# A change to a kernel

A Trainium2 kernel in Tile. Each change is traced through the code before it is run; then its result is given, and at the end why.

## The inputs

From the reference program:

~~~python
kernel_name = 'mk_perceiver_d2_seqx_r2_9aad09'
~~~

The reference program's inputs, by name, type and shape:

~~~text
x: float32 [16, 64, 512]
ctx_512: float32 [16, 1601, 256]
L0_xattn_Wq: float32 [512, 512]
L0_xattn_bq: float32 [512]
L0_xattn_Wk: float32 [256, 512]
L0_xattn_bk: float32 [512]
L0_xattn_Wv: float32 [256, 512]
L0_xattn_bv: float32 [512]
L0_xattn_Wo: float32 [512, 512]
L0_xattn_bo: float32 [512]
L0_attn_W_logA: float32 [16, 1, 32]
L0_attn_b_logA: float32 [16, 1]
L0_attn_W_XBC: float32 [16, 160, 32]
L0_attn_b_XBC: float32 [16, 160]
L0_attn_W_gate: float32 [16, 32, 32]
L0_attn_b_gate: float32 [16, 32]
L0_attn_W_out: float32 [512, 512]
L0_attn_b_out: float32 [512]
L0_ffn_router_w: float32 [16, 512]
L0_ffn_router_b: float32 [16]
L0_ffn_w1: float32 [2048, 512]
L0_ffn_b1: float32 [2048]
L0_ffn_w2: float32 [512, 2048]
L0_ffn_b2: float32 [512]
L1_xattn_Wq: float32 [512, 512]
L1_xattn_bq: float32 [512]
L1_xattn_Wk: float32 [256, 512]
L1_xattn_bk: float32 [512]
L1_xattn_Wv: float32 [256, 512]
L1_xattn_bv: float32 [512]
L1_attn_Wq: float32 [512, 64]
L1_attn_Wk: float32 [512, 64]
L1_attn_Wv: float32 [512, 512]
L1_ffn_w_gate: float32 [1536, 512]
L1_ffn_w_up: float32 [1536, 512]
L1_ffn_w_down: float32 [512, 1536]
~~~

## The kernel

This version passes the check below.

~~~python
import math
from contextlib import ExitStack
import concourse.bass as bass
import concourse.tile as tile
from concourse import bass_isa, mybir
from concourse._compat import with_exitstack
from concourse.masks import make_identity
F32 = mybir.dt.float32
AF = mybir.ActivationFunctionType
ALU = mybir.AluOpType
AX = mybir.AxisListType
PSUM = bass.MemoryType.PSUM
P = 128
B, LQ, D = 16, 64, 512
NT = B * LQ
G = NT // P
LK, CD = 1601, 256
KC = (LK + P - 1) // P
KQ = ((0, 401), (401, 400), (801, 400), (1201, 400))
KB = ((0, 512), (512, 512), (1024, 512), (1536, 65))
NBLK, TOPK = 16, 4
FI = 1536
FC = FI // P
LN_EPS = 1e-5
NEG = -1.0e30
RND = 12582912.0
QMAX = 32767.0
C_BQ0, C_BK0, C_BB, C_BC, C_BG, C_B1, C_BQ1, C_BK1, NCOL = 0, 4, 8, 16, 24, 28, 44, 48, 52
R_BV0, R_BO0, R_BX, R_BOUT, R_B2, R_BV1, R_BA, R_RB, NROW = (
    0, 512, 1024, 1536, 2048, 2560, 3072, 3088, 3104)
def nkeys(c):
    return min(P, LK - c * P)
@with_exitstack
def perceiver_kernel(ctx: ExitStack, tc: tile.TileContext, x_d, ctxT_d, ctx_d, cols_d, rows_d,
                     wq0_d, wkv0_d, wo0_d, wm_d, wout_d, rw_d, w1_d, w2_d, wq1_d, wkv1_d,
                     wqk_d, wv2_d, wgate_d, wup_d, wdown_d, out_d):
    nc = tc.nc
    v, s, pe, gp = nc.vector, nc.scalar, nc.tensor, nc.gpsimd
    def pool(stack, name, bufs=1, side="left", **kw):
        return stack.enter_context(
            tc.tile_pool(name=name, bufs=bufs, side=side, reuse_waits="tile", **kw))
    def mm(out, lhsT, rhs, start=True, stop=True):
        pe.matmul(out, lhsT=lhsT, rhs=rhs, start=start, stop=stop)
    turn = [0]
    def evac(out, in_):
        turn[0] += 1
        if turn[0] % 2:
            v.tensor_copy(out, in_)
        else:
            s.copy(out, in_)
    const = pool(ctx, "const")
    small = pool(ctx, "small", bufs=4)
    x = const.tile([P, G, D], F32, name="x", tag="x")
    for g in range(G):
        nc.sync.dma_start(out=x[:, g, :], in_=x_d[g * P:(g + 1) * P, :])
    cols = const.tile([P, NCOL], F32, name="cols", tag="cols")
    nc.sync.dma_start(out=cols, in_=cols_d)
    ident = const.tile([P, P], F32, name="ident", tag="ident")
    make_identity(nc, ident)
    eps = const.tile([P, 1], F32, name="eps", tag="eps")
    gp.memset(eps, LN_EPS)
    def col(at, n=1):
        return cols[:, at:at + n]
    early = ctx.enter_context(ExitStack())
    wpool = pool(early, "wpool", bufs=4, side="right")
    rpool = pool(early, "rpool", side="right")
    def load_w(name, src):
        n = src.shape[1]
        t = wpool.tile([P, n], F32, name=name, tag="w", padded_shape=[P, 2080])
        nc.sync.dma_start(out=t, in_=src)
        return t
    wq0 = load_w("wq0", wq0_d).rearrange("p (c e) -> p c e", c=4)
    wkv0 = load_w("wkv0", wkv0_d).rearrange("p (k c e) -> p k c e", k=2, c=2)
    rows = rpool.tile([P, NROW], F32, name="rows", tag="rows")
    gp.dma_start(out=rows, in_=rows_d.partition_broadcast(P))
    def row(at, n=D):
        return rows[:, at:at + n]
    def ln_transposed(xnT, xn_pool, ps_pool, seen=None):
        st = xn_pool.tile([P, G, 6], F32, name="st", tag="st", bufs=1)
        mv = xn_pool.tile([P, G, 2], F32, name="mv", tag="mv", bufs=1)
        rstd = xn_pool.tile([P, G], F32, name="rstd", tag="rstd", bufs=1)
        for g in range(G):
            v.bn_stats(st[:, g, :], x[:, g, :])
            v.bn_aggr(mv[:, g, :], st[:, g, :])
        s.activation(rstd, mv[:, :, 1], AF.Sqrt, bias=eps)
        v.reciprocal(rstd, rstd)
        for g in range(G):
            xn = xn_pool.tile([P, D], F32, name="xn", tag="xn")
            v.tensor_scalar(xn, x[:, g, :], mv[:, g, 0:1], rstd[:, g:g + 1],
                            ALU.subtract, ALU.mult)
            ps = ps_pool.tile([P, 4, P], F32, name="ps", tag="mm")
            for c in range(4):
                pe.transpose(ps[:, c, :], xn[:, c * P:(c + 1) * P], ident)
            s.copy(xnT[:, :, g * P:(g + 1) * P], ps)
            if seen is not None:
                seen(g, ps)
    def add_rows(at):
        for g in range(G):
            gp.tensor_tensor(x[:, g, :], x[:, g, :], row(at), ALU.add)
    with ExitStack() as st1:
        ctxp = pool(st1, "ctxp", bufs=2)
        qop = pool(st1, "qop")
        qo = qop.tile([P, 4, NT], F32, name="qo", tag="qo")
        qbd = [qop.tile([P, 4, P], F32, name=f"qbd{i}", tag=f"qbd{i}") for i in range(2)]
        for t in qbd:
            gp.memset(t, 0.0)
        ctxT = {}
        def load_ctx(b):
            ctxT[b] = ctxp.tile([P, 2, LK], F32, name="ctxT", tag="ctxT")
            nc.sync.dma_start(out=ctxT[b], in_=ctxT_d[b].rearrange("(c p) k -> p c k", p=P))
        load_ctx(0)
        load_ctx(1)
        with ExitStack() as stq:
            xtp = pool(stq, "xtp0")
            xnp = pool(stq, "xnp0", bufs=3)
            psq = pool(stq, "psq0", bufs=4, space=PSUM)
            xnT = xtp.tile([P, 4, NT], F32, name="xnT", tag="xnT")
            ln_transposed(xnT, xnp, psq)
            for h in range(2):
                for e in range(4):
                    ps = psq.tile([P, 512], F32, name="ps", tag="mm")
                    for c in range(4):
                        mm(ps, wq0[:, c, e * P:(e + 1) * P], xnT[:, c, h * 512:(h + 1) * 512],
                           c == 0, c == 3)
                    v.tensor_scalar(qo[:, e, h * 512:(h + 1) * 512], ps, col(C_BQ0 + e),
                                    1.0 / math.sqrt(32), ALU.add, ALU.mult)
        add_rows(R_BO0)
        wo0 = load_w("wo0", wo0_d).rearrange("p (c e) -> p c e", c=4)
        ktp = pool(st1, "ktp", bufs=2)
        vp = pool(st1, "vp", bufs=2 * KC)
        ep = pool(st1, "ep", bufs=2)
        ps_sc = pool(st1, "ps_sc", space=PSUM)
        ps_av = pool(st1, "ps_av", space=PSUM)
        ps_mm = pool(st1, "ps_mm", bufs=3, space=PSUM)
        kts, vts, avs, ons, sums = {}, {}, {}, {}, {}
        def k_proj(b, c):
            kt = kts[b, c] = ktp.tile([P, LK], F32, name="kt", tag="kt")
            for o, n in KQ:
                ps = ps_mm.tile([P, 512], F32, name="ps", tag="mm")
                for i in range(2):
                    mm(ps[:, :n], wkv0[:, 0, i, c * P:(c + 1) * P], ctxT[b][:, i, o:o + n],
                       i == 0, i == 1)
                s.activation(kt[:, o:o + n], ps[:, :n], AF.Identity, bias=col(C_BK0 + c))
        def v_proj(b, k):
            n = nkeys(k)
            t = vts[b, k] = vp.tile([P, D], F32, name="vt", tag="vt")
            ps = ps_mm.tile([P, 512], F32, name="ps", tag="mm")
            for i in range(2):
                mm(ps[:n, :], ctxT[b][:, i, k * P:k * P + n], wkv0[:, 1, i, :], i == 0, i == 1)
            v.tensor_tensor(t[:n, :], ps[:n, :], row(R_BV0)[:n, :], ALU.add)
        def make_qbd(b):
            for j in range(4):
                gp.tensor_copy(
                    qbd[b % 2][32 * j:32 * j + 32, :, (j % 2) * LQ:(j % 2 + 1) * LQ],
                    qo[32 * j:32 * j + 32, :, b * LQ:(b + 1) * LQ])
        def scores(b, c, p):
            if (c, p) == (0, 0):
                sums[b] = small.tile([P, 8], F32, name="sums", tag="sums")
            sc = ps_sc.tile([P, 4 * 512], F32, name="sc", tag="sc")
            for o, n in KB:
                mm(sc[:, o:o + n], qbd[b % 2][64 * p:64 * p + 64, c, :],
                   kts[b, c][64 * p:64 * p + 64, o:o + n])
            nmax = small.tile([P, 1], F32, name="nmax", tag="nmax")
            v.tensor_reduce(nmax, sc[:, :LK], AX.X, ALU.max, negate=True)
            es = ep.tile([P, LK], F32, name="es", tag="es")
            pair = 2 * c + p
            s.activation(es, sc[:, :LK], AF.Exp, bias=nmax,
                         accum_out=sums[b][:, pair:pair + 1])
            return b, pair, es
        def transposed(es, ep_, ps_):
            at = ep_.tile([P, KC, P], F32, name="at", tag="at")
            for k0 in range(0, KC, 4):
                ks = range(k0, min(k0 + 4, KC))
                ps = ps_.tile([P, 4, P], F32, name="ps", tag="mm")
                for k in ks:
                    n = nkeys(k)
                    pe.transpose(ps[:n, k - k0, :], es[:, k * P:k * P + n], ident)
                n = nkeys(ks[-1]) if len(ks) == 1 else P
                evac(at[:n, k0:k0 + len(ks), :], ps[:n, :len(ks), :])
            return at
        def attend(b, pair, es):
            at = transposed(es, ep, ps_mm)
            if pair == 0:
                avs[b] = ps_av.tile([P, 8, 64], F32, name="av", tag="av")
            for k in range(KC):
                n = nkeys(k)
                mm(avs[b][:, pair, :], at[:n, k, :], vts[b, k][:n, pair * 64:(pair + 1) * 64],
                   k == 0, k == KC - 1)
            if pair == 7:
                rs = small.tile([P, 8], F32, name="rs", tag="rs")
                v.reciprocal(rs, sums[b])
                on = ep.tile([P, 8, 32], F32, name="on", tag="on")
                for r in range(2):
                    h = slice(64 * r, 64 * r + 64)
                    v.tensor_tensor(on[h], avs[b][h, :, 32 * r:32 * r + 32],
                                    rs[h].unsqueeze(2).to_broadcast([64, 8, 32]), ALU.mult)
                ps = ps_mm.tile([P, 2, P], F32, name="ps", tag="mm")
                for pg in range(2):
                    pe.transpose(ps[:, pg, :],
                                 on[:, 4 * pg:4 * pg + 4, :].rearrange("p a d -> p (a d)"), ident)
                v.tensor_copy(qo[:, :, b * LQ:(b + 1) * LQ],
                              ps.rearrange("p a (r q) -> p (a r) q", r=2))
                if b % 2:
                    g = b // 2
                    po = ps_mm.tile([P, 512], F32, name="ps", tag="mm")
                    for i in range(4):
                        mm(po, qo[:, i, g * P:(g + 1) * P], wo0[:, i, :], i == 0, i == 3)
                    v.tensor_tensor(x[:, g, :], x[:, g, :], po, ALU.add)
        k_proj(0, 0)
        for k in range(KC):
            v_proj(0, k)
        make_qbd(0)
        pending = None
        for b in range(B):
            for c in range(4):
                if c == 3 and b + 2 < B:
                    load_ctx(b + 2)
                for p in range(2):
                    new = scores(b, c, p)
                    if pending is not None:
                        attend(*pending)
                    pending = new
                    if p == 0:
                        if c < 3:
                            k_proj(b, c + 1)
                        elif b + 1 < B:
                            k_proj(b + 1, 0)
                            make_qbd(b + 1)
                    elif b + 1 < B:
                        for k in range(KC * c // 4, KC * (c + 1) // 4):
                            v_proj(b + 1, k)
        attend(*pending)
        wm = load_w("wm", wm_d)
        wout = load_w("wout", wout_d).rearrange("p (c e) -> p c e", c=4)
    ffn0 = ctx.enter_context(ExitStack())
    w1p = pool(ffn0, "w1p", side="right")
    w1 = w1p.tile([P, 4, 2048], F32, name="w1", tag="w1")
    nc.sync.dma_start(out=w1, in_=w1_d.rearrange("p (c f) -> p c f", c=4))
    with ExitStack() as st2:
        big = pool(st2, "big2")
        tri = big.tile([P, P], F32, name="tri", tag="tri")
        mask = big.tile([P, P], F32, name="mask", tag="mask")
        ones = big.tile([P, P], F32, name="ones", tag="ones")
        gp.memset(ones, 1.0)
        for t, on_, off in ((tri, 1.0, 0.0), (mask, 0.0, NEG)):
            gp.memset(t, on_)
            gp.affine_select(out=t, in_=t, pattern=[[1, P]], compare_op=ALU.is_ge, fill=off,
                             base=0, channel_multiplier=-1)
            gp.memset(t[0:64, 64:128], off)
        wX = wm[:, 0:512].rearrange("p (c e) -> p c e", c=4)
        wB = wm[:, 512:1024].rearrange("p (c e) -> p c e", c=4)
        wC = wm[:, 1024:1536].rearrange("p (c e) -> p c e", c=4)
        wG = wm[:, 1536:2048].rearrange("p (c e) -> p c e", c=4)
        wA = wm[:, 2048:2064].rearrange("p (c e) -> p c e", c=4)
        xnT = big.tile([P, 4, NT], F32, name="xnT", tag="xnT")
        gT = big.tile([P, 4, NT], F32, name="gT", tag="gT")
        X = big.tile([P, G, D], F32, name="X", tag="X")
        la = big.tile([P, G, 16], F32, name="la", tag="la")
        cum = big.tile([P, G, 16], F32, name="cum", tag="cum")
        bcp = pool(st2, "bcp")
        tmp = pool(st2, "tmp2", bufs=2)
        ps2 = pool(st2, "ps2", bufs=2, space=PSUM)
        ln_transposed(xnT, tmp, ps2)
        add_rows(R_BOUT)
        for g in range(G):
            t = slice(g * P, (g + 1) * P)
            ps = ps2.tile([P, 512], F32, name="ps", tag="mm")
            pa = ps2.tile([P, 16], F32, name="pa", tag="pa")
            for c in range(4):
                mm(ps[:, c * P:(c + 1) * P], xnT[:, c, t], wX[:, c, :])
                mm(pa[:, 4 * c:4 * c + 4], xnT[:, c, t], wA[:, c, :])
            xb = tmp.tile([P, D], F32, name="xb", tag="xb")
            v.tensor_tensor(xb, ps, row(R_BX), ALU.add)
            s.activation(X[:, g, :], xb, AF.Silu)
            v.tensor_tensor(la[:, g, :], pa, row(R_BA, 16), ALU.add)
            pc = ps2.tile([P, 16], F32, name="pc", tag="pa")
            mm(pc, tri, la[:, g, :])
            v.tensor_copy(cum[:, g, :], pc)
        for c in range(4):
            for h in range(2):
                t = slice(h * 512, (h + 1) * 512)
                ps = ps2.tile([P, 512], F32, name="ps", tag="mm")
                mm(ps, wG[:, c, :], xnT[:, c, t])
                v.tensor_scalar(gT[:, c, t], ps, col(C_BG + c), None, ALU.add)
        for hh in range(2):
            BT = bcp.tile([P, 4, NT], F32, name="BT", tag="BT")
            CT = bcp.tile([P, 4, NT], F32, name="CT", tag="CT")
            for m in range(4):
                pair = 4 * hh + m
                r = slice(64 * (m % 2), 64 * (m % 2) + 64)
                for t_, w_, b_ in ((BT, wB, C_BB), (CT, wC, C_BC)):
                    for h in range(2):
                        t = slice(h * 512, (h + 1) * 512)
                        ps = ps2.tile([P, 512], F32, name="ps", tag="mm")
                        mm(ps, w_[r, pair // 2, :], xnT[r, pair // 2, t])
                        s.activation(t_[:, m, t], ps, AF.Silu, bias=col(b_ + pair))
            for g in range(G):
                t = slice(g * P, (g + 1) * P)
                py = ps2.tile([P, 2, P], F32, name="py", tag="pa")
                for r in range(2):
                    lah = la[:, g, 8 * hh + r:8 * hh + 8:2].unsqueeze(2).to_broadcast([P, 4, P])
                    cuh = cum[:, g, 8 * hh + r:8 * hh + 8:2].unsqueeze(2).to_broadcast([P, 4, P])
                    tri4 = tri.unsqueeze(1).to_broadcast([P, 4, P])
                    mask4 = mask.unsqueeze(1).to_broadcast([P, 4, P])
                    rt = tmp.tile([P, 4, P], F32, name="rt", tag="rt")
                    gp.tensor_tensor(rt, tri4, lah, ALU.mult)
                    pd = ps2.tile([P, 4, P], F32, name="pd", tag="mm")
                    mm(pd.rearrange("p a b -> p (a b)"), ones, rt.rearrange("p a b -> p (a b)"))
                    pg = ps2.tile([P, 4, P], F32, name="pg", tag="pg")
                    for m in range(4):
                        mm(pg[:, m, :], BT[64 * r:64 * r + 64, m, t], CT[64 * r:64 * r + 64, m, t])
                    df = tmp.tile([P, 4, P], F32, name="df", tag="df")
                    v.tensor_tensor(df, pd, cuh, ALU.subtract)
                    gp.tensor_tensor(df, df, mask4, ALU.add)
                    s.activation(df, df, AF.Exp)
                    mt = tmp.tile([P, 4, P], F32, name="mt", tag="mt")
                    v.tensor_tensor(mt, df, pg, ALU.mult)
                    for m in range(4):
                        head = 8 * hh + 2 * m + r
                        j = head % 4
                        mm(py[32 * j:32 * j + 32, m // 2, :], X[:, g, head * 32:head * 32 + 32],
                           mt[:, m, :])
                v.tensor_tensor(gT[:, 2 * hh:2 * hh + 2, t], gT[:, 2 * hh:2 * hh + 2, t], py,
                                ALU.mult)
        for g in range(G):
            po = ps2.tile([P, 512], F32, name="ps", tag="mm")
            for c in range(4):
                mm(po, gT[:, c, g * P:(g + 1) * P], wout[:, c, :], c == 0, c == 3)
            v.tensor_tensor(x[:, g, :], x[:, g, :], po, ALU.add)
    with ExitStack() as st3:
        big = pool(st3, "big3")
        rw = big.tile([P, 4, NBLK], F32, name="rw", tag="rw")
        nc.sync.dma_start(out=rw, in_=rw_d.rearrange("p (c f) -> p c f", c=4))
        w2 = big.tile([P, NBLK, D], F32, name="w2", tag="w2")
        nc.sync.dma_start(out=w2, in_=w2_d.rearrange("p (i e) -> p i e", i=NBLK))
        wq1 = load_w("wq1", wq1_d).rearrange("p (c e) -> p c e", c=4)
        wkv1 = load_w("wkv1", wkv1_d)
        before = big.tile([P, NBLK, NBLK], F32, name="before", tag="before")
        gp.memset(before, 1.0)
        gp.affine_select(out=before, in_=before, pattern=[[1, NBLK], [-1, NBLK]],
                         compare_op=ALU.is_gt, fill=0.0, base=0, channel_multiplier=0)
        sel = big.tile([NBLK, NBLK, P], F32, name="sel", tag="sel")
        gp.tensor_copy(sel, ident[0:NBLK, 0:NBLK].unsqueeze(2).to_broadcast([NBLK, NBLK, P]))
        xnT = big.tile([P, 4, NT], F32, name="xnT", tag="xnT")
        negT = big.tile([NBLK, NT], F32, name="negT", tag="negT")
        hp = pool(st3, "hp")
        tmp = pool(st3, "tmp3", bufs=2)
        ps3 = pool(st3, "ps3", bufs=6, space=PSUM)
        psr = pool(st3, "psr", bufs=2, space=PSUM)
        ln_transposed(xnT, tmp, ps3)
        add_rows(R_B2)
        lg = tmp.tile([P, G, NBLK], F32, name="lg", tag="lg", bufs=1)
        for g in range(G):
            pr = psr.tile([P, P], F32, name="pr", tag="pr")
            for c in range(4):
                mm(pr[:, :NBLK], xnT[:, c, g * P:(g + 1) * P], rw[:, c, :], c == 0, c == 3)
            v.tensor_tensor(lg[:, g, :], pr[:, :NBLK], row(R_RB, NBLK), ALU.add)
        for q in range(2):
            l4 = lg[:, 4 * q:4 * q + 4, :]
            shape = [P, 4, NBLK, NBLK]
            li = l4.unsqueeze(3).to_broadcast(shape)
            lj = l4.unsqueeze(2).to_broadcast(shape)
            gt = tmp.tile(shape, F32, name="gt", tag="gt", bufs=1)
            eq = tmp.tile(shape, F32, name="eq", tag="eq", bufs=1)
            v.tensor_tensor(gt, lj, li, ALU.is_gt)
            v.tensor_tensor(eq, lj, li, ALU.is_equal)
            v.tensor_tensor(eq, eq, before.unsqueeze(1).to_broadcast(shape), ALU.mult)
            v.tensor_tensor(gt, gt, eq, ALU.add)
            rank = tmp.tile([P, 4, NBLK], F32, name="rank", tag="rank", bufs=1)
            v.tensor_reduce(rank, gt, AX.X, ALU.add)
            v.tensor_scalar(rank, rank, TOPK - 0.5, NEG, ALU.is_gt, ALU.mult)
            pr = psr.tile([NBLK, 4, P], F32, name="pt", tag="pr")
            for i in range(4):
                pe.transpose(pr[:, i, :], rank[:, i, :], ident)
            s.copy(negT[:, q * 512:(q + 1) * 512], pr.rearrange("p a b -> p (a b)"))
        for q in range(2):
            t = slice(q * 512, (q + 1) * 512)
            hT = hp.tile([P, NBLK, 512], F32, name="hT", tag="hT")
            for i in range(NBLK):
                ps = ps3.tile([P, 512], F32, name="ps", tag="mm")
                for c in range(4):
                    mm(ps, w1[:, c, i * P:(i + 1) * P], xnT[:, c, t], c == 0, False)
                mm(ps, sel[:, i, :], negT[:, t], False, True)
                if i % 2:
                    s.activation(hT[:, i, :], ps, AF.Relu, bias=col(C_B1 + i))
                else:
                    v.tensor_scalar(hT[:, i, :], ps, col(C_B1 + i), 0.0, ALU.add, ALU.max)
            for k in range(4):
                g = 4 * q + k
                po = ps3.tile([P, 512], F32, name="ps", tag="mm")
                for i in range(NBLK):
                    mm(po, hT[:, i, k * P:(k + 1) * P], w2[:, i, :], i == 0, i == NBLK - 1)
                v.tensor_tensor(x[:, g, :], x[:, g, :], po, ALU.add)
    ffn0.close()
    with ExitStack() as st4:
        ctxp = pool(st4, "ctxp4", bufs=3)
        cT, cN = {}, {}
        def load_both(b):
            cT[b] = ctxp.tile([P, 2, LK], F32, name="cT", tag="cT")
            nc.sync.dma_start(out=cT[b], in_=ctxT_d[b].rearrange("(c p) k -> p c k", p=P))
            cN[b] = ctxp.tile([P, KC, CD], F32, name="cN", tag="cN")
            full = (KC - 1) * P
            nc.sync.dma_start(out=cN[b][:, :KC - 1, :],
                              in_=ctx_d[b, :full].rearrange("(k p) c -> p k c", p=P))
            nc.sync.dma_start(out=cN[b][:LK - full, KC - 1, :], in_=ctx_d[b, full:])
        for b in range(3):
            load_both(b)
        wkT = wkv1[:, 0:1024].rearrange("p (c e) -> p c e", c=4)
        wv1 = wkv1[:, 1024:2048].rearrange("p (c e) -> p c e", c=2)
        qp = pool(st4, "qp4")
        qtT = qp.tile([P, 2, NT], F32, name="qtT", tag="qtT")
        qbk = qp.tile([P, G], F32, name="qbk", tag="qbk")
        with ExitStack() as stq:
            xtp = pool(stq, "xtp4")
            xnp = pool(stq, "xnp4", bufs=3)
            psq = pool(stq, "psq4", bufs=4, space=PSUM)
            psb = pool(stq, "psb4", space=PSUM)
            xnT = xtp.tile([P, 4, NT], F32, name="xnT", tag="xnT")
            qT = xtp.tile([P, 4, NT], F32, name="qT", tag="qT")
            ln_transposed(xnT, xnp, psq)
            for h in range(2):
                t = slice(h * 512, (h + 1) * 512)
                for e in range(4):
                    ps = psq.tile([P, 512], F32, name="ps", tag="mm")
                    for c in range(4):
                        mm(ps, wq1[:, c, e * P:(e + 1) * P], xnT[:, c, t], c == 0, c == 3)
                    s.activation(qT[:, e, t], ps, AF.Identity, bias=col(C_BQ1 + e))
                for c in range(2):
                    ps = psq.tile([P, 512], F32, name="ps", tag="mm")
                    for e in range(4):
                        mm(ps, wkT[:, e, c * P:(c + 1) * P], qT[:, e, t], e == 0, e == 3)
                    evac(qtT[:, c, t], ps)
            pb = psb.tile([P, G], F32, name="pb", tag="pb")
            for g in range(G):
                for e in range(4):
                    mm(pb[:, g:g + 1], qT[:, e, g * P:(g + 1) * P], col(C_BK1 + e), e == 0, e == 3)
            v.tensor_copy(qbk, pb)
        add_rows(R_BV1)
        ep4 = pool(st4, "ep4", bufs=2)
        ps_sc = pool(st4, "ps_sc4", space=PSUM)
        ps_av = pool(st4, "ps_av4", space=PSUM)
        ps_mm = pool(st4, "ps_mm4", bufs=3, space=PSUM)
        def scores4(g):
            sc = ps_sc.tile([P, 4 * 512], F32, name="sc", tag="sc")
            for r in range(2):
                b = 2 * g + r
                for o, n in KB:
                    for c in range(2):
                        mm(sc[64 * r:64 * r + 64, o:o + n], qtT[:, c, b * LQ:(b + 1) * LQ],
                           cT[b][:, c, o:o + n], c == 0, c == 1)
            top = small.tile([P, 1], F32, name="top", tag="top")
            v.tensor_reduce(top, sc[:, :LK], AX.X, ALU.max)
            sh = small.tile([P, 1], F32, name="sh", tag="sh")
            v.tensor_tensor(top, top, qbk[:, g:g + 1], ALU.add)
            v.tensor_tensor(sh, qbk[:, g:g + 1], top, ALU.subtract)
            es = ep4.tile([P, LK], F32, name="es", tag="es")
            sm = small.tile([P, 1], F32, name="sm", tag="sm")
            s.activation(es, sc[:, :LK], AF.Exp, bias=sh, accum_out=sm)
            return g, es, sm
        def attend4(g, es, sm):
            at = transposed(es, ep4, ps_mm)
            u = ps_av.tile([P, CD], F32, name="u", tag="u")
            for r in range(2):
                b = 2 * g + r
                for k in range(KC):
                    n = nkeys(k)
                    mm(u[64 * r:64 * r + 64, :], at[:n, k, 64 * r:64 * r + 64], cN[b][:n, k, :],
                       k == 0, k == KC - 1)
            rs = small.tile([P, 1], F32, name="rs1", tag="rs1")
            v.reciprocal(rs, sm)
            us = ep4.tile([P, CD], F32, name="us", tag="us")
            v.tensor_scalar(us, u, rs, None, ALU.mult)
            ps = ps_mm.tile([P, 2, P], F32, name="ps", tag="mm")
            for c in range(2):
                pe.transpose(ps[:, c, :], us[:, c * P:(c + 1) * P], ident)
            uT = ep4.tile([P, 2, P], F32, name="uT", tag="uT")
            evac(uT, ps)
            po = ps_mm.tile([P, 512], F32, name="ps", tag="mm")
            for c in range(2):
                mm(po, uT[:, c, :], wv1[:, c, :], c == 0, c == 1)
            v.tensor_tensor(x[:, g, :], x[:, g, :], po, ALU.add)
        pending = None
        for g in range(G):
            new = scores4(g)
            if pending is not None:
                attend4(*pending)
            for b in (2 * g + 3, 2 * g + 4):
                if b < B:
                    load_both(b)
            pending = new
        attend4(*pending)
    early.close()
    wug = pool(ctx, "wug", side="right", bufs=2)
    wst = pool(ctx, "wst", side="right", bufs=2)
    wgT = wug.tile([P, 4, FI], F32, name="wgT", tag="wf")
    wuT = wug.tile([P, 4, FI], F32, name="wuT", tag="wf")
    def dequant(src, dst, ps_pool):
        w = wst.tile([P, 16, 32], F32, name="w", tag="wraw")
        nc.sync.dma_start(out=w, in_=src.rearrange("p (b i) -> p b i", b=16))
        sc = wst.tile([P, 16], F32, name="wsc", tag="wsc")
        inv = wst.tile([P, 16], F32, name="winv", tag="winv")
        v.tensor_reduce(sc, w, AX.X, ALU.max, apply_absolute_value=True)
        v.tensor_scalar(sc, sc, 1.0 / 7.0, 1e-12, ALU.mult, ALU.max)
        v.reciprocal(inv, sc)
        q = wst.tile([P, 16, 32], F32, name="wq", tag="wq")
        gp.tensor_tensor(q, w, inv.unsqueeze(2).to_broadcast([P, 16, 32]), ALU.mult)
        v.tensor_scalar(q, q, RND, RND + 7.0, ALU.add, ALU.min)
        v.tensor_scalar(q, q, RND - 8.0, RND, ALU.max, ALU.subtract)
        gp.tensor_tensor(q, q, sc.unsqueeze(2).to_broadcast([P, 16, 32]), ALU.mult)
        ps = ps_pool.tile([P, 4, P], F32, name="psw", tag="psw")
        qf = q.rearrange("p b i -> p (b i)")
        for c in range(4):
            pe.transpose(ps[:, c, :], qf[:, c * P:(c + 1) * P], ident)
        evac(dst, ps)
    with ExitStack() as st5:
        big = pool(st5, "big5")
        wqk = big.tile([P, 4, P], F32, name="wqk", tag="wqk")
        nc.sync.dma_start(out=wqk, in_=wqk_d.rearrange("p (c e) -> p c e", c=4))
        wv2 = big.tile([P, 4, D], F32, name="wv2", tag="wv2")
        nc.sync.dma_start(out=wv2, in_=wv2_d.rearrange("p (c e) -> p c e", c=4))
        mask5 = big.tile([P, P], F32, name="mask5", tag="mask5")
        gp.memset(mask5, 0.0)
        gp.affine_select(out=mask5, in_=mask5, pattern=[[-1, P]], compare_op=ALU.is_ge,
                         fill=NEG, base=0, channel_multiplier=1)
        gp.memset(mask5[64:128, 0:64], NEG)
        xnT = big.tile([P, 4, NT], F32, name="xnT", tag="xnT")
        QT = big.tile([64, NT], F32, name="QT", tag="QT")
        KT = big.tile([64, NT], F32, name="KT", tag="KT")
        V = big.tile([P, G, D], F32, name="V", tag="V")
        tmp = pool(st5, "tmp5", bufs=2)
        ps5 = pool(st5, "ps5", bufs=4, space=PSUM)
        psw = pool(st5, "psw", bufs=2, space=PSUM)
        ln_transposed(xnT, tmp, ps5)
        for h in range(2):
            t = slice(h * 512, (h + 1) * 512)
            for n, dst in enumerate((QT, KT)):
                ps = ps5.tile([P, 512], F32, name="ps", tag="mm")
                for c in range(4):
                    mm(ps[:64, :], wqk[:, c, 64 * n:64 * n + 64], xnT[:, c, t], c == 0, c == 3)
                evac(dst[:, t], ps[:64, :])
        jobs = []
        for w_d, dst in ((wgate_d, wgT), (wup_d, wuT)):
            for f in range(FC):
                jobs.append((w_d[f * P:(f + 1) * P, :], dst[:, :, f * P:(f + 1) * P]))
        for g in range(G):
            t = slice(g * P, (g + 1) * P)
            ps = ps5.tile([P, 512], F32, name="ps", tag="mm")
            for c in range(4):
                mm(ps, xnT[:, c, t], wv2[:, c, :], c == 0, c == 3)
            evac(V[:, g, :], ps)
            ps = ps5.tile([P, P], F32, name="ps", tag="mm")
            mm(ps, QT[:, t], KT[:, t])
            sm = tmp.tile([P, P], F32, name="sm5", tag="sm5")
            v.tensor_tensor(sm, ps, mask5, ALU.add)
            nm = small.tile([P, 1], F32, name="nm5", tag="nm5")
            v.tensor_reduce(nm, sm, AX.X, ALU.max, negate=True)
            v.tensor_scalar(nm, nm, 0.125, None, ALU.mult)
            e = tmp.tile([P, P], F32, name="e5", tag="e5")
            den = small.tile([P, 1], F32, name="den", tag="den")
            s.activation(e, sm, AF.Exp, bias=nm, scale=0.125, accum_out=den)
            for job in jobs[3 * g:3 * g + 3]:
                dequant(*job, psw)
            ps = ps5.tile([P, P], F32, name="ps", tag="mm")
            pe.transpose(ps, e, ident)
            eT = tmp.tile([P, P], F32, name="eT", tag="eT")
            evac(eT, ps)
            rs = small.tile([P, 1], F32, name="rs5", tag="rs5")
            v.reciprocal(rs, den)
            po = ps5.tile([P, 512], F32, name="ps", tag="mm")
            mm(po, eT, V[:, g, :])
            v.scalar_tensor_tensor(x[:, g, :], po, rs, x[:, g, :], ALU.mult, ALU.add)
    with ExitStack() as st6:
        big = pool(st6, "big6")
        gate = big.tile([P, FC, NT], F32, name="gate", tag="gate")
        up = big.tile([P, FC, NT], F32, name="up", tag="up")
        mx = big.tile([P, 5, 24], F32, name="mx", tag="mx")
        tmp = pool(st6, "tmp6", bufs=2)
        ps6 = pool(st6, "ps6", bufs=5, space=PSUM)
        psw = pool(st6, "psw6", bufs=2, space=PSUM)
        def absmax(i, k, in_):
            axis = AX.XY if len(in_.shape) == 3 else AX.X
            v.tensor_reduce(mx[:, i, k:k + 1], in_, axis, ALU.max, apply_absolute_value=True)
        def scale_of(i, n):
            m = small.tile([P, 1], F32, name="qm", tag="qm")
            v.tensor_reduce(m, mx[:, i, :n], AX.X, ALU.max)
            a = small.tile([P, 1], F32, name="qa", tag="qa")
            gp.partition_all_reduce(a, m, P, bass_isa.ReduceOp.max)
            st = small.tile([P, 1], F32, name="qs", tag=f"qs{i}", bufs=1)
            inv = small.tile([P, 1], F32, name="qi", tag=f"qi{i}", bufs=1)
            v.tensor_scalar(st, a, 1.0 / QMAX, 1e-12, ALU.mult, ALU.max)
            v.reciprocal(inv, st)
            return st, inv
        def qdq(t, scale, clip=v):
            st, inv = scale
            v.tensor_scalar(t, t, inv, RND, ALU.mult, ALU.add)
            clip.tensor_scalar(t, t, RND + QMAX, RND - QMAX - 1.0, ALU.min, ALU.max)
            v.tensor_scalar(t, t, RND, st, ALU.subtract, ALU.mult)
        with ExitStack() as stx:
            xtp = pool(stx, "xtp6")
            xnp = pool(stx, "xnp6", bufs=2)
            xqT = xtp.tile([P, 4, NT], F32, name="xqT", tag="xqT")
            ln_transposed(xqT, xnp, ps6, seen=lambda g, ps: absmax(0, g, ps))
            sx = scale_of(0, G)
            for c in range(4):
                qdq(xqT[:, c, :], sx)
            for i, w_, dst in ((1, wgT, gate), (2, wuT, up)):
                for f in range(FC):
                    for h in range(2):
                        ps = ps6.tile([P, 512], F32, name="ps", tag="mm")
                        for c in range(4):
                            mm(ps, w_[:, c, f * P:(f + 1) * P], xqT[:, c, h * 512:(h + 1) * 512],
                               c == 0, c == 3)
                        s.copy(dst[:, f, h * 512:(h + 1) * 512], ps)
                        absmax(i, 2 * f + h, ps)
        sgate = scale_of(1, 24)
        sup = scale_of(2, 24)
        wdT = wug.tile([P, FC, D], F32, name="wdT", tag="wf")
        for f in range(FC):
            gt = gate[:, f, :]
            qdq(gt, sgate)
            sg = tmp.tile([P, NT], F32, name="sg", tag="sg")
            s.activation(sg, gt, AF.Sigmoid)
            v.tensor_scalar(sg, sg, 65536.0, RND, ALU.mult, ALU.add)
            gp.tensor_scalar(sg, sg, RND + 65535.0, RND, ALU.min, ALU.max)
            v.tensor_scalar(sg, sg, RND, 1.0 / 65536.0, ALU.subtract, ALU.mult)
            v.tensor_tensor(gt, gt, sg, ALU.mult)
            absmax(3, f, gt)
            o, k = divmod(f, 3)
            dequant(wdown_d[o * P:(o + 1) * P, k * 512:(k + 1) * 512],
                    wdT[:, 4 * k:4 * k + 4, o * P:(o + 1) * P], psw)
        sgs = scale_of(3, FC)
        for f in range(FC):
            qdq(gate[:, f, :], sgs)
            qdq(up[:, f, :], sup, gp)
            v.tensor_tensor(gate[:, f, :], gate[:, f, :], up[:, f, :], ALU.mult)
            absmax(4, f, gate[:, f, :])
        so = scale_of(4, FC)
        for f in range(FC):
            qdq(gate[:, f, :], so, gp if f % 2 else v)
        for g in range(G):
            po = ps6.tile([P, 512], F32, name="ps", tag="mm")
            for f in range(FC):
                mm(po, gate[:, f, g * P:(g + 1) * P], wdT[:, f, :], f == 0, f == FC - 1)
            ot = tmp.tile([P, D], F32, name="ot", tag="ot")
            v.tensor_tensor(ot, x[:, g, :], po, ALU.add)
            nc.sync.dma_start(out=out_d[g * P:(g + 1) * P, :], in_=ot)
def _layouts(a):
    import numpy as np
    def rows_p(w):
        n = w.shape[0] // P
        return w.reshape(n, P, -1).transpose(1, 0, 2).reshape(P, -1)
    def cols_p(b):
        return b.reshape(-1, P).T
    def pairs_p(b):
        return b.reshape(8, P).T
    W = a["L0_attn_W_XBC"]
    bX = a["L0_attn_b_XBC"]
    def block_diagonal(w, width):
        out = np.zeros((4, 32, 4, width), w.dtype)
        o = w.shape[1]
        for j in range(4):
            at = (j * o) % width
            out[j, :, :, at:at + o] = w[j::4].transpose(2, 0, 1)
        return out.reshape(P, 4 * width)
    wm = np.concatenate([
        block_diagonal(W[:, :32], 128), block_diagonal(W[:, 32:96], 128),
        block_diagonal(W[:, 96:], 128), block_diagonal(a["L0_attn_W_gate"], 128),
        block_diagonal(a["L0_attn_W_logA"], 4)], axis=1)
    cols = np.concatenate([
        cols_p(a["L0_xattn_bq"]), cols_p(a["L0_xattn_bk"]), pairs_p(bX[:, 32:96]),
        pairs_p(bX[:, 96:]), cols_p(a["L0_attn_b_gate"]), cols_p(a["L0_ffn_b1"]),
        cols_p(a["L1_xattn_bq"]), cols_p(a["L1_xattn_bk"])], axis=1)
    rows = np.concatenate([
        a["L0_xattn_bv"], a["L0_xattn_bo"], bX[:, :32].reshape(-1), a["L0_attn_b_out"],
        a["L0_ffn_b2"], a["L1_xattn_bv"], a["L0_attn_b_logA"].reshape(-1), a["L0_ffn_router_b"]])
    wo = a["L0_xattn_Wo"].reshape(2, 4, 2, 32, D).transpose(1, 3, 0, 2, 4).reshape(P, 4 * D)
    out = {
        "x": a["x"].reshape(NT, D),
        "ctxT": a["ctx_512"].transpose(0, 2, 1),
        "ctx": a["ctx_512"],
        "cols": cols,
        "rows": rows,
        "wq0": rows_p(a["L0_xattn_Wq"]),
        "wkv0": np.concatenate([rows_p(a["L0_xattn_Wk"]), rows_p(a["L0_xattn_Wv"])], axis=1),
        "wo0": wo,
        "wm": wm,
        "wout": rows_p(a["L0_attn_W_out"].T),
        "rw": rows_p(a["L0_ffn_router_w"].T),
        "w1": rows_p(a["L0_ffn_w1"].T),
        "w2": rows_p(a["L0_ffn_w2"].T),
        "wq1": rows_p(a["L1_xattn_Wq"]),
        "wkv1": np.concatenate([rows_p(a["L1_xattn_Wk"].T), rows_p(a["L1_xattn_Wv"])], axis=1),
        "wqk": rows_p(np.concatenate([a["L1_attn_Wq"], a["L1_attn_Wk"]], axis=1)),
        "wv2": rows_p(a["L1_attn_Wv"]),
        "wgate": a["L1_ffn_w_gate"],
        "wup": a["L1_ffn_w_up"],
        "wdown": a["L1_ffn_w_down"],
    }
    return {k: np.ascontiguousarray(t) for k, t in out.items()}
def kernel(**inputs):
    import numpy as _np
    import concourse.bacc as _bacc
    import concourse.tile as _tile
    from concourse import mybir as _mybir
    from concourse.bass_utils import run_bass_kernel_spmd as _run
    nc = _bacc.Bacc("TRN2", target_bir_lowering=False, num_devices=1)
    arrays, args = {}, []
    for name, a in _layouts({k: _np.asarray(t) for k, t in inputs.items()}).items():
        arrays[f"in_{name}_dram"] = a
        args.append(nc.dram_tensor(f"in_{name}_dram", a.shape, _mybir.dt.from_np(a.dtype),
                                   kind="ExternalInput").ap())
    args.append(nc.dram_tensor("out_0_dram", (NT, D), F32, kind="ExternalOutput").ap())
    with _tile.TileContext(nc) as tc:
        perceiver_kernel(tc, *args)
    r = _run(nc, [arrays], core_ids=[0])
    return r.results[0]["out_0_dram"].reshape(B, LQ, D)
~~~

## The check

Each version is built for the chip and then run in the instruction-level simulator with its race detector on. The run must end, and the outputs must be finite and agree with the reference within bounds. A version can fail by a data race, a semaphore race, a deadlock, NaN or inf, wrong values, a read of memory that it has not written, or a refusal by the build. The simulator fills memory that was never written with NaN and refuses most reads of bytes that still belong to an earlier tile. Tile gives a tile its slot at its first write; tiles of one tag take their slots in the order in which the code first writes them, while other ready work may be reordered; a deadlock over slots is found when the kernel is built. The race detector takes semaphore waits and drains, with what follows from them, as order. Queue order serves between TensorE's matmuls and transposes, except in the row-tile case below; on another engine it does not order a compute instruction's write after an earlier compute instruction's read, whatever the distance. It also counts as data races, when nothing orders them, two engines on one PSUM bank and 32-partition quadrant, reads included; two matmuls from different row tiles of one tiling mode into one bank and quadrant; and two Pool instructions in which different Q7 cores both read or both write the same 16 partitions, the cores being counted from each operand's start partition. A wait on an engine's compute instruction covers its earlier compute instructions. Most reads of SBUF or PSUM bytes last written under another tensor's name are refused, padding included.

## Change 1, to the kernel above

~~~diff
--- before.py
+++ after.py
@@ -238,95 +238,119 @@
     nc.sync.dma_start(out=w1, in_=w1_d.rearrange("p (c f) -> p c f", c=4))
     with ExitStack() as st2:
         big = pool(st2, "big2")
-        tri = big.tile([P, P], F32, name="tri", tag="tri")
-        mask = big.tile([P, P], F32, name="mask", tag="mask")
-        ones = big.tile([P, P], F32, name="ones", tag="ones")
-        gp.memset(ones, 1.0)
-        for t, on_, off in ((tri, 1.0, 0.0), (mask, 0.0, NEG)):
-            gp.memset(t, on_)
-            gp.affine_select(out=t, in_=t, pattern=[[1, P]], compare_op=ALU.is_ge, fill=off,
-                             base=0, channel_multiplier=-1)
-            gp.memset(t[0:64, 64:128], off)
-        wX = wm[:, 0:512].rearrange("p (c e) -> p c e", c=4)
+        upto = big.tile([P, LQ], F32, name="upto", tag="upto")
+        later = big.tile([P, P], F32, name="later", tag="later")
+        gp.memset(upto, 1.0)
+        gp.memset(later, 1.0)
+        for at in (0, 64):
+            gp.affine_select(out=upto[at:at + 64], in_=upto[at:at + 64], pattern=[[1, LQ]],
+                             compare_op=ALU.is_ge, fill=0.0, base=0, channel_multiplier=-1)
+        gp.affine_select(out=later, in_=later, pattern=[[-1, P]], compare_op=ALU.is_gt,
+                         fill=0.0, base=0, channel_multiplier=1)
+        gp.memset(later[64:128, 0:64], 0.0)
+        wXA = big.tile([P, 4, 132], F32, name="wXA", tag="wXA")
+        nc.sync.dma_start(out=wXA[:, :, 0:128],
+                          in_=wm_d[:, 0:512].rearrange("p (c e) -> p c e", c=4))
+        nc.sync.dma_start(out=wXA[:, :, 128:132],
+                          in_=wm_d[:, 2048:2064].rearrange("p (c e) -> p c e", c=4))
         wB = wm[:, 512:1024].rearrange("p (c e) -> p c e", c=4)
         wC = wm[:, 1024:1536].rearrange("p (c e) -> p c e", c=4)
         wG = wm[:, 1536:2048].rearrange("p (c e) -> p c e", c=4)
-        wA = wm[:, 2048:2064].rearrange("p (c e) -> p c e", c=4)
         xnT = big.tile([P, 4, NT], F32, name="xnT", tag="xnT")
         gT = big.tile([P, 4, NT], F32, name="gT", tag="gT")
         X = big.tile([P, G, D], F32, name="X", tag="X")
         la = big.tile([P, G, 16], F32, name="la", tag="la")
-        cum = big.tile([P, G, 16], F32, name="cum", tag="cum")
         bcp = pool(st2, "bcp")
         tmp = pool(st2, "tmp2", bufs=2)
         ps2 = pool(st2, "ps2", bufs=2, space=PSUM)
+        pw2 = pool(st2, "pw2", bufs=3, space=PSUM)
         ln_transposed(xnT, tmp, ps2)
         add_rows(R_BOUT)
+        def wide(name):
+            return pw2.tile([P, 2, 512], F32, name=name, tag="wide")
         for g in range(G):
             t = slice(g * P, (g + 1) * P)
-            ps = ps2.tile([P, 512], F32, name="ps", tag="mm")
-            pa = ps2.tile([P, 16], F32, name="pa", tag="pa")
-            for c in range(4):
-                mm(ps[:, c * P:(c + 1) * P], xnT[:, c, t], wX[:, c, :])
-                mm(pa[:, 4 * c:4 * c + 4], xnT[:, c, t], wA[:, c, :])
+            ps = wide("pxa")
+            for c in range(4):
+                mm(ps[:, c // 2, (c % 2) * 132:(c % 2) * 132 + 132], xnT[:, c, t], wXA[:, c, :])
+            pv = ps[:, :, 0:264].rearrange("p h (c e) -> p h c e", c=2)
             xb = tmp.tile([P, D], F32, name="xb", tag="xb")
-            v.tensor_tensor(xb, ps, row(R_BX), ALU.add)
+            v.tensor_tensor(xb.rearrange("p (h c e) -> p h c e", h=2, c=2), pv[:, :, :, 0:128],
+                            row(R_BX).rearrange("p (h c e) -> p h c e", h=2, c=2), ALU.add)
             s.activation(X[:, g, :], xb, AF.Silu)
-            v.tensor_tensor(la[:, g, :], pa, row(R_BA, 16), ALU.add)
-            pc = ps2.tile([P, 16], F32, name="pc", tag="pa")
-            mm(pc, tri, la[:, g, :])
-            v.tensor_copy(cum[:, g, :], pc)
+            v.tensor_tensor(la[:, g, :].rearrange("p (h c e) -> p h c e", h=2, c=2),
+                            pv[:, :, :, 128:132],
+                            row(R_BA, 16).rearrange("p (h c e) -> p h c e", h=2, c=2), ALU.add)
         for c in range(4):
             for h in range(2):
                 t = slice(h * 512, (h + 1) * 512)
                 ps = ps2.tile([P, 512], F32, name="ps", tag="mm")
                 mm(ps, wG[:, c, :], xnT[:, c, t])
                 v.tensor_scalar(gT[:, c, t], ps, col(C_BG + c), None, ALU.add)
-        for hh in range(2):
-            BT = bcp.tile([P, 4, NT], F32, name="BT", tag="BT")
-            CT = bcp.tile([P, 4, NT], F32, name="CT", tag="CT")
-            for m in range(4):
-                pair = 4 * hh + m
-                r = slice(64 * (m % 2), 64 * (m % 2) + 64)
+        bcs = {}
+        def make_bc(h):
+            BT = bcp.tile([P, 8, 512], F32, name="BT", tag="BT")
+            CT = bcp.tile([P, 8, 512], F32, name="CT", tag="CT")
+            bcs[h] = BT, CT
+            t = slice(h * 512, (h + 1) * 512)
+            for c in range(4):
                 for t_, w_, b_ in ((BT, wB, C_BB), (CT, wC, C_BC)):
-                    for h in range(2):
-                        t = slice(h * 512, (h + 1) * 512)
-                        ps = ps2.tile([P, 512], F32, name="ps", tag="mm")
-                        mm(ps, w_[r, pair // 2, :], xnT[r, pair // 2, t])
-                        s.activation(t_[:, m, t], ps, AF.Silu, bias=col(b_ + pair))
-            for g in range(G):
-                t = slice(g * P, (g + 1) * P)
-                py = ps2.tile([P, 2, P], F32, name="py", tag="pa")
+                    ps = wide("pbc")
+                    for r in range(2):
+                        k = slice(64 * r, 64 * r + 64)
+                        mm(ps[:, r, :], w_[k, c, :], xnT[k, c, t])
+                    for r in range(2):
+                        pair = 2 * c + r
+                        s.activation(t_[:, pair, :], ps[:, r, :], AF.Silu, bias=col(b_ + pair))
+        def front(g):
+            BT, CT = bcs[g // 4]
+            shape = [P, 2, 8, LQ]
+            upto4 = upto.unsqueeze(1).unsqueeze(1).to_broadcast(shape)
+            lah = la[:, g, :].rearrange("p (m r) -> p r m", r=2).unsqueeze(3).to_broadcast(shape)
+            rt = tmp.tile(shape, F32, name="rt", tag="rt")
+            gp.tensor_tensor(rt, upto4, lah, ALU.mult)
+            pd = wide("pd")
+            for r in range(2):
+                mm(pd[:, r, :], later, rt[:, r].rearrange("p m i -> p (m i)"))
+            pg = wide("pg")
+            for m in range(8):
                 for r in range(2):
-                    lah = la[:, g, 8 * hh + r:8 * hh + 8:2].unsqueeze(2).to_broadcast([P, 4, P])
-                    cuh = cum[:, g, 8 * hh + r:8 * hh + 8:2].unsqueeze(2).to_broadcast([P, 4, P])
-                    tri4 = tri.unsqueeze(1).to_broadcast([P, 4, P])
-                    mask4 = mask.unsqueeze(1).to_broadcast([P, 4, P])
-                    rt = tmp.tile([P, 4, P], F32, name="rt", tag="rt")
-                    gp.tensor_tensor(rt, tri4, lah, ALU.mult)
-                    pd = ps2.tile([P, 4, P], F32, name="pd", tag="mm")
-                    mm(pd.rearrange("p a b -> p (a b)"), ones, rt.rearrange("p a b -> p (a b)"))
-                    pg = ps2.tile([P, 4, P], F32, name="pg", tag="pg")
-                    for m in range(4):
-                        mm(pg[:, m, :], BT[64 * r:64 * r + 64, m, t], CT[64 * r:64 * r + 64, m, t])
-                    df = tmp.tile([P, 4, P], F32, name="df", tag="df")
-                    v.tensor_tensor(df, pd, cuh, ALU.subtract)
-                    gp.tensor_tensor(df, df, mask4, ALU.add)
-                    s.activation(df, df, AF.Exp)
-                    mt = tmp.tile([P, 4, P], F32, name="mt", tag="mt")
-                    v.tensor_tensor(mt, df, pg, ALU.mult)
-                    for m in range(4):
-                        head = 8 * hh + 2 * m + r
-                        j = head % 4
-                        mm(py[32 * j:32 * j + 32, m // 2, :], X[:, g, head * 32:head * 32 + 32],
-                           mt[:, m, :])
-                v.tensor_tensor(gT[:, 2 * hh:2 * hh + 2, t], gT[:, 2 * hh:2 * hh + 2, t], py,
-                                ALU.mult)
-        for g in range(G):
+                    k = slice(64 * r, 64 * r + 64)
+                    for b in range(2):
+                        at = (g % 4) * P + 64 * b
+                        mm(pg[64 * b:64 * b + 64, r, m * LQ:(m + 1) * LQ],
+                           BT[k, m, at:at + LQ], CT[k, m, at:at + LQ])
+            ea = tmp.tile(shape, F32, name="ea", tag="ea")
+            s.activation(ea.rearrange("p r m i -> p r (m i)"), pd, AF.Exp)
+            mt = tmp.tile(shape, F32, name="mt", tag="mt")
+            v.tensor_tensor(mt, pg.rearrange("p r (m i) -> p r m i", m=8), upto4, ALU.mult)
+            v.tensor_tensor(mt, mt, ea, ALU.mult)
+            return g, mt
+        def back(g, mt):
+            py = wide("py")
+            pv = py[:, :, 0:256].rearrange("p b (c i) -> p b c i", c=4)
+            for c in range(4):
+                for b in range(2):
+                    k = slice(64 * b, 64 * b + 64)
+                    for j in range(4):
+                        head = 4 * c + j
+                        mm(pv[32 * j:32 * j + 32, b, c, :], X[k, g, head * 32:head * 32 + 32],
+                           mt[k, head % 2, head // 2, :])
+            gv = gT[:, :, g * P:(g + 1) * P].rearrange("p c (b i) -> p b c i", b=2)
+            v.tensor_tensor(gv, gv, pv, ALU.mult)
             po = ps2.tile([P, 512], F32, name="ps", tag="mm")
             for c in range(4):
                 mm(po, gT[:, c, g * P:(g + 1) * P], wout[:, c, :], c == 0, c == 3)
             v.tensor_tensor(x[:, g, :], x[:, g, :], po, ALU.add)
+        pending = None
+        for g in range(G):
+            if g % 4 == 0:
+                make_bc(g // 4)
+            new = front(g)
+            if pending is not None:
+                back(*pending)
+            pending = new
+        back(*pending)
     with ExitStack() as st3:
         big = pool(st3, "big3")
         rw = big.tile([P, 4, NBLK], F32, name="rw", tag="rw")
~~~

### Trace

1. Hunks in order.
 - Constants: `tri`, `mask`, `ones` go; `upto` [P,64] and `later` [P,P] come, built on Pool.
 - `wXA` [P,4,132] is filled by two DMAs from `wm_d`; the `wX`, `wA` views and `cum` go.
 - PSUM: `ps2` keeps only tag "mm" (2 buffers); `pw2` adds tag "wide", 3 buffers of [P,2,512].
 - The X/logA loop uses `pxa`, with strided views of two banks.
 - `make_bc(h)`: BT and CT become [P,8,512], by token half.
 - `front(g)`: `rt`, `ea`, `mt` of [P,2,8,64], two buffers each; `pd`, `pg`.
 - `back(g, mt)`: `py`, the gate multiply, the output projection; a pipeline one group deep.

2. PSUM space. "mm" is [P,4,P] or [P,512], one bank each, so 2 banks. "wide" is 2·512·4 = 4096 B, two banks, times 3 = 6. The total is 8 banks, exactly the eight present. `ps_sc`, `ps_av` and `ps_mm` closed with `st1`.

3. Constants. Is the new decay the same? `later[p,s]` keeps 1 where p−s > 0, and `later[64:128, 0:64]` is zeroed, so the ones are s < p within one block. `upto` is 1 where i ≥ local p, if the channel count in `upto[at:at+64]` starts at the operand's first partition; the Trainium skill does not say. On that reading `pd[s,i]` sums la over s < p ≤ i, which equals the old `pd − cum[s]`. Where i < s the sum is empty and the exponential is 1; `v.tensor_tensor(mt, pg..., upto4, ALU.mult)` zeroes those elements. No infinity arises from the masking.

4. `wXA`. Columns 0:128 and 128:132 are written under that name before the matmuls read all 132. `pxa` places c=0 at bank 0 columns 0–131, c=1 at 132–263, c=2 and c=3 likewise in bank 1. The reads cover exactly 0:264 of each bank. Each bank has 1056 B written, under 2 KiB, and each matmul is its own group, so `first_mm` clearing bits harms no partial sum.

5. `make_bc`. Row tile r=0 (partitions 0–63) writes `ps[:, 0, :]`, row tile r=1 writes `ps[:, 1, :]`: different banks. For h=0, c=0 the pairs are 0 and 1; for c=3, 6 and 7, matching the old `pair // 2` and `pair % 2`. The ScalarE reads of a tile come behind its matmuls through Tile's semaphores, and both banks belong to one tile tracked by bank.

6. `front`. First trip g=0: `pg[64*b.., r, m*64..]` uses operands on rows 64r and writes bank r, so one bank never sees two row tiles. Column tiles b=0 and b=1 write separate quadrants. Middle trip g=3: `at` is 384 or 448, ending at 512. Last trip g=7: `bcs[1]`, the same offsets. `rt[:, r]` flattens to 512 columns, one bank of `pd`. Head = 2m+r in `lah`, and `mt[k, head % 2, head // 2, :]` picks the same pair.

7. `back`. Rows 64b write bank b; j picks quadrant 32j. Row tiles are again separated by bank. `pv` covers 4·64 = 256 columns of each bank, all written. `gv` and `pv` have the same p b c i order; VectorE has one PSUM input, `pv`. In `front`, `pg` is the only PSUM input and `upto4` lies in SBUF. Pool's `rt` multiply has no PSUM operand.

8. Slots. Order of "wide": 8 pxa, 8 pbc, pd0, pg0, pd1, pg1, py0, and so on. pg1 takes a slot after `ea` of g=0 reads pd0; py0 follows the `mt` read of pg0. At g=4 `make_bc(1)` reuses the single BT slot, whose last reader is `front(3)`, already written; `back(3)` reads neither BT nor CT. `mt` of g=2 waits on `back(0)`, written before it. No cycle.

9. SBUF space: did the larger tiles fit? Live outside `st2`: x 16384, cols 208, ident 512, eps 4, together 17108 (17152 padded to 32 B). Right side: `wpool` 4·2080·4 = 33280, rows 3104·4 = 12416, `w1` 4·2048·4 = 32768; sum 78464. `early.close()` and `ffn0.close()` come later, so all are held.

10. Inside `st2`. `big2`: upto 256, later 512, wXA 4·132·4 = 2112, xnT, gT and X 3·16384 = 49152, la 512; sum 52544. `bcp`: 2·16384 = 32768. `tmp2`: xn 4096, st 192, mv 64, rstd 32, xb 4096, and rt, ea, mt each 2·8·64·4 = 4096 times 2 buffers, 24576; sum 33056.

11. Total without `small`: 17152 + 78464 + 52544 + 32768 + 33056 = 213984. `small`: twelve four-buffer tags at 32 B padded are 1536, ten one-buffer qs/qi tags 320; sum 1856. Total 215840 B. The Trainium skill's SBUF page gives 224 KiB active less 16 KiB of descriptor scratch, about 208 KiB = 212992 B. The excess is 2848 B; even without any of `small` it is 992 B.

12. Is that limit consistent with the passing code? Old `st2`: tri, mask, ones, cum in place of the new constants, 832 less, and 12288 less in rt/df/mt, so 202720. `st3`: 97472 outside, big 62720, hp 32768, tmp 13344, sum 206304. `st6`, largest among those added: const and small 19008, wug 49152, wst 8448, big6 98784, tmp6 12288, xtp6 and xnp6 20768, sum 208448. All lie under 212992; the new stage alone lies over.

13. Could anything free room? xn, st, mv and xb keep slots in `tmp2`, because different tags do not share. `wm` no longer needs its X part, but `wpool` still holds four padded slots. Nothing printed closes before `st2` ends.

14. Weighing. The arithmetic, row tiles, banks and slot order all close, apart from the partition base of `affine_select`, a possible value fault. The space excess is fixed at build time and would be met before any instruction runs. The forecast is a refusal for want of SBUF, with the exact usable limit the remaining doubt.

Verdict before the run: the build refuses it (chance of passing: 13 in 100).

### Result

The version was refused by the build.

~~~text
ValueError: Not enough space for pool "tmp2" with 32.28125 kb per partition, max_allocated=0 in MemoryType.SB. There was 29.34375 kb per partition left
  Pool allocated at kernel.py:40
  line 738, in kernel: perceiver_kernel(tc, *args)
~~~

## Trying a fix

Step 11 already found this excess. The message's 32.28125 kb is step 10's 33056 B for `tmp2`; 29.34375 kb is 30048 B, so 3008 B are missing. Sharing the `xn` slots with the equally large `xb` frees 4096 B.

~~~diff
--- before.py
+++ after.py
@@ -275,5 +275,5 @@
                 mm(ps[:, c // 2, (c % 2) * 132:(c % 2) * 132 + 132], xnT[:, c, t], wXA[:, c, :])
             pv = ps[:, :, 0:264].rearrange("p h (c e) -> p h c e", c=2)
-            xb = tmp.tile([P, D], F32, name="xb", tag="xb")
+            xb = tmp.tile([P, D], F32, name="xb", tag="xn")
             v.tensor_tensor(xb.rearrange("p (h c e) -> p h c e", h=2, c=2), pv[:, :, :, 0:128],
                             row(R_BX).rearrange("p (h c e) -> p h c e", h=2, c=2), ALU.add)
~~~

`tmp2` falls to 28960 B, 1088 B under the space left. All eight `xn` tiles are written before the first `xb`, and every `xb` is written whole before `Silu` reads it, so slot order closes. No tile grows. What remains is what the refusal hid: the partition base of `affine_select` on `upto[64:128]`, PSUM at exactly eight banks, and the new row tiles. These weigh moderately. Chance of passing: 80 in 100.

The patched version passed the check.

The run confirms the forecast: with `tag="xn"` on `xb` the build finds room, and the simulator finds no fault; nothing was run on a chip. The patch cures the fault, since 4096 B are really freed. It gives up the overlap of separate slots: the first `xb` tiles wait for the transposes that read the last `xn` tiles. Giving `rt` one buffer would also free 4096 B, untried.

## Why change 1 failed

The rule: all pools open at one time must fit the partition together. The build enforces it, and the Trainium skill's SBUF page gives the usable size as about 208 KiB. Before the change, the twelve kilobytes fewer in `rt`, `df` and `mt`, and slightly smaller constants, kept this stage well inside it.

On a chip. The build refuses this version, so no program exists and nothing reaches a chip.

The trace in hindsight. Steps 9 to 11 decided it, with the pool sum of step 10 exact.

Step 11 is false in two numbers: "The excess is 2848 B" and "even without any of `small` it is 992 B". The build's figures give 3008 B, and 1152 B without `small`. Both are 160 B low because they rest on a limit of 212992 B: the trace's own sums and the message imply 212832 B, and nothing printed shows whether the limit is lower or something uncounted is held.

Step 3 left the partition base of `affine_select` on `upto[at:at + 64]` open. The patched version keeps those lines and passes, so the simulator run agrees with that reading. The PSUM, row-tile and slot findings of steps 2 and 4 to 8 stand in that version too.

To carry over. When a change enlarges or adds tiles, count each tag times its buffers and sum every pool still open at that point, those on the other side and their padded slots included, in bytes against the usable partition.
